# A change to a kernel

A Trainium2 kernel in raw Bass. Each change is traced through the code before it is run; then its result is given, and at the end why.

## The inputs

From the reference program:

~~~python
kernel_name = 'mk_perceiver_d2_seqx_r2_6d8007'
~~~

The reference program's inputs, by name, type and shape:

~~~text
x: float32 [32, 32, 512]
ctx_1024: float32 [32, 257, 512]
L0_xattn_Wq: float32 [512, 512]
L0_xattn_bq: float32 [512]
L0_xattn_Wk: float32 [512, 512]
L0_xattn_bk: float32 [512]
L0_xattn_Wv: float32 [512, 512]
L0_xattn_bv: float32 [512]
L0_attn_ln_gamma: float32 [512]
L0_attn_ln_beta: float32 [512]
L0_attn_w_qkv: float32 [3072, 512]
L0_attn_w_out: float32 [512, 1024]
L0_attn_b_out: float32 [512]
L0_ffn_gate_w: float32 [16, 512]
L0_ffn_gate_bias: float32 [16]
L0_ffn_w1: float32 [16, 256, 512]
L0_ffn_w2: float32 [16, 512, 256]
L0_ffn_w3: float32 [16, 256, 512]
L0_ffn_ws1: float32 [256, 512]
L0_ffn_ws2: float32 [512, 256]
L0_ffn_ws3: float32 [256, 512]
L1_xattn_W_Q: float32 [512, 512]
L1_xattn_b_Q: float32 [512]
L1_xattn_W_K: float32 [512, 512]
L1_xattn_b_K: float32 [512]
L1_xattn_W_V: float32 [512, 512]
L1_xattn_b_V: float32 [512]
L1_xattn_W_O: float32 [512, 512]
L1_xattn_b_O: float32 [512]
L1_attn_wq: float32 [512, 64]
L1_attn_wk: float32 [512, 64]
L1_attn_wv: float32 [512, 64]
L1_attn_fcq_w: float32 [64, 1024]
L1_attn_fcq_b: float32 [1024]
L1_attn_fck_w: float32 [64, 1024]
L1_attn_fck_b: float32 [1024]
L1_attn_fcv_w: float32 [64, 1024]
L1_attn_fcv_b: float32 [1024]
L1_attn_fco_w: float32 [1024, 512]
L1_attn_fco_b: float32 [512]
L1_ffn_w12: float32 [8, 2048, 512]
L1_ffn_w3: float32 [8, 512, 1024]
L1_ffn_gate_w: float32 [8, 512]
~~~

## The kernel

This version passes the check below. Parts that the changes do not touch are left out, as marked.

~~~python
from contextlib import ExitStack
import numpy as np
import concourse.bass as bass
from concourse import mybir
F32 = mybir.dt.float32
F32R = mybir.dt.float32r
U32 = mybir.dt.uint32
ALU = mybir.AluOpType
ACT = mybir.ActivationFunctionType
AX_X = mybir.AxisListType.X
P = 128
B, NQ, D = 32, 32, 512
S = 257
SE = 258
T = B * NQ
NT = T // P
SEQ = P // NQ
DC = D // P
HALF = 512
# ... lines 20 to 25 left out
XH, XD = 16, 32
UNIT = 6 * D
# ... lines 28 to 38 left out
        self.engine, self.sem, self.done, self.turn, self.k, self.per = engine, sem, 0, 0, 0, 0
    def enter(self, turn, per):
        self.turn, self.per, self.k = turn * per, per, 0
    def leave(self, turns):
        assert self.k == self.per, (self.k, self.per)
        self.done, self.turn, self.k, self.per = self.done + turns * self.per, 0, 0, 0
# ... lines 45 to 53 left out
    def take(self, *shape):
        n = int(np.prod(shape))
        at, self.at = self.at, self.at + n + n % 2
        assert self.at <= self.size, ("arena", self.at, self.size)
        ap = self.tensor[:, at:at + n]
        if len(shape) > 1:
            names = "abcd"[:len(shape)]
            ap = ap.rearrange(f"p ({' '.join(names)}) -> p {' '.join(names)}", **dict(zip(names, shape)))
        return ap
def routed_tiles(layer):
    return ((K0, K1)[layer] * T + (E0, E1)[layer] * (P - 1)) // P
def build(nc, d, out):
    with ExitStack() as ctx:
# ... lines 67 to 72 left out
        def gather_sem(name):
            return nc.alloc_semaphore(name=name)
        def free_semaphores():
            with nc.Block() as block:
                @block.sync
                def _(eng):
                    numbers = sorted(s.num for s in layer_sems)
# ... lines 80 to 88 left out
        ident = sb("ident", [P, P])
# ... lines 90 to 93 left out
        sorted_rows, y_scratch = ([nc.dram_tensor(f"e{layer}_{name}", [routed_tiles(layer) * P, D + extra * (K0, K1)[layer]],
                                                  F32, kind="Internal").ap() for layer in range(2)]
                                  for name, extra in (("sorted", 2), ("y_scratch", 0)))
        s_zeroed = [gather_sem(f"e{layer}_zeroed") for layer in range(2)]
        banks = ctx.enter_context(nc.psum_tensor("banks", [P, 8, 512], F32))
# ... lines 99 to 110 left out
        def layer_norm(tag, affine=None, ahead=None, keep=None):
# ... lines 112 to 132 left out
            with nc.Block() as block:
# ... lines 134 to 210 left out
                def _(eng):
                    for n in range(NT):
# ... lines 213 to 215 left out
                        for c in range(DC):
                            ins = pe.transpose(banks[:, n % L, c * P:(c + 1) * P], xn[n % LX][:, c * P:(c + 1) * P], ident[:])
# ... lines 218 to 241 left out
        def gain_loads(eng=None):
# ... lines 243 to 248 left out
        def cross_one_head():
# ... lines 250 to 280 left out
            def load_rows(eng, n, u):
                eng.dma_start(cl[u][0:SEQ, :], d["ctxLast"][bass.ds(SEQ * n, SEQ), :]).then_inc(s_cl[u], 16)
                for j in range(SEQ):
                    eng.dma_start(cn[u][j], d["ctx"][SEQ * n + j, 0:2 * P, :]
                                  .rearrange("(k p) e -> p k e", p=P)).then_inc(s_ctx[u][j], 16)
# ... lines 286 to 290 left out
            with nc.sbuf_tensor("ra_fold", [P, R_FOLD], F32R) as ra2:
# ... lines 292 to 294 left out
                with nc.Block() as block:
                    @block.sync
                    def _(eng):
# ... lines 298 to 304 left out
                        load_rows(eng, 0, 0)
# ... lines 306 to 308 left out
                    def _(eng):
                        pool.memset(ident[:], 0.0).then_inc(s_id, 1)
# ... lines 311 to 313 left out
                        pool.affine_select(out=ident[:], in_=ident[:], compare_op=ALU.not_equal, fill=1.0,
# ... lines 315 to 389 left out
                    def _(eng):
# ... lines 391 to 399 left out
                        for c in range(DC):
                            cols = slice(c * P, (c + 1) * P)
                            for k in range(DC):
                                ins = mm3(banks[:, MB + c, :], wq[0][:, k, cols], wq[1][:, k, cols], wk[0][:, k, :], wk[1][:, k, :],
                                          k == 0, k == DC - 1)
                            ins.then_inc(s_fold, 1)
                        def turn(n):
# ... lines 407 to 409 left out
                            for c in range(DC):
                                ins = pe.transpose(banks[:, n % L, c * P:(c + 1) * P], xn[n % L][:, c * P:(c + 1) * P], ident[:])
# ... lines 412 to 427 left out
            with nc.sbuf_tensor("fa_cross", [P, F_CROSS], F32) as fa2:
# ... lines 429 to 431 left out
                with nc.Block() as block:
                    @block.sync
                    def _(eng):
                        load_turned(eng, 1, 1)
                        load_rows(eng, 1, 1)
# ... lines 437 to 453 left out
                    def _(eng):
                        for j, (h, c) in enumerate(jobs):
                            cols, tok = slice(c * P, (c + 1) * P), slice(h * HALF, (h + 1) * HALF)
# ... lines 457 to 460 left out
                            for k in range(DC):
                                ins = mm3(banks[:, MB + j % 4, :], m[0][:, k, cols], m[1][:, k, cols], xh[:, k, tok], xl[:, k, tok],
# ... lines 463 to 478 left out
                with nc.Block() as block:
                    @block.sync
                    def _(eng):
                        gain_loads(eng)
                        with eng.Fori(0, NT // 2 - 1) as i:
                            for u in range(2):
# ... lines 485 to 488 left out
                                load_rows(eng, n + 2, u)
# ... lines 490 to 583 left out
                    def _(eng):
# ... lines 585 to 597 left out
                        def turn_p(n, u):
                            eng.wait_ge(s_last, n + 1)
                            eng.wait_ge(s_pt, n + 1)
                            for k in range(2):
                                pe.transpose(banks[:, 2 + u, k * P:(k + 1) * P], pr[u][:, k * P:(k + 1) * P], ident[:])
                            pe.transpose(banks[0:SEQ, 2 + u, 2 * P:3 * P], last[u], ident[:]).then_inc(s_tp, 1)
# ... lines 604 to 617 left out
                        def turn_a(n, u):
                            eng.wait_ge(s_a, n + 1 + LEAD)
                            eng.wait_ge(s_al, n + 1)
                            for c in range(DC):
                                ins = pe.transpose(banks[:, 6, c * P:(c + 1) * P], a[u][:, c * P:(c + 1) * P], ident[:])
# ... lines 623 to 779 left out
        def half_of_heads(tag, low_rank, hh, scale, HD, EC, bo, pb, mask, ss, bqc, bkc, rqk, rv, buffers, programs,
# ... lines 781 to 789 left out
            with nc.Block() as block:
# ... lines 791 to 824 left out
                def _(eng):
                    for j, (k, e, h) in enumerate(jobs):
                        if j >= NB:
                            eng.wait_ge(s_out, j - NB + 1)
                        cols, tok = slice(e * P, (e + 1) * P), slice(h * HALF, (h + 1) * HALF)
                        eng.wait_ge(s_w[0 if low_rank else k], 1)
                        if low_rank:
                            rows = slice(DH * k, DH * k + DH)
                            ins = mm3(banks[:, j % NB, :], wqk[0][rows, cols], wqk[1][rows, cols],
                                      rqk[0][rows, tok], rqk[1][rows, tok])
                        else:
                            w = (wq, wk)[k]
                            for c in range(DC):
                                ins = mm3(banks[:, j % NB, :], w[0][:, c, cols], w[1][:, c, cols], xh[:, c, tok],
# ... lines 839 to 862 left out
            with nc.Block() as block:
# ... lines 864 to 867 left out
                else:
                    @block.sync
                    def _(eng):
                        layer = int(low_rank)
                        for rows in (sorted_rows[layer], y_scratch[layer]):
                            wide = rows.rearrange("(j p) d -> p j d", p=P)
                            eng.dma_start(wide, zeros[:, 0:rows.shape[1]].unsqueeze(1)
                                          .to_broadcast(wide.shape)).then_inc(s_zeroed[layer], 16)
# ... lines 876 to 939 left out
                def _(eng):
                    links = Links(eng, s_links)
                    eng.sem_inc(s_xa, LEAD)
                    def shifted(n, u):
# ... lines 944 to 951 left out
                        else:
                            source = by_bank(ss[u])
                            links.link(dve.copy_predicated(source, by_bank(mask).bitcast(U32), bs))
# ... lines 955 to 1058 left out
        def both_halves(tag, scale, HD, EC, bo, pb, bqc, bkc, rqk, rv, q1k1, buffers, programs):
# ... lines 1060 to 1065 left out
            with nc.Block() as block:
# ... lines 1067 to 1090 left out
                def _(eng):
                    for j, (hh, k, e, h) in enumerate(jobs):
                        if j >= NB:
                            eng.wait_ge((s_out_v, s_out_a)[j % 2], (j - NB) // 2 + 1)
                        cols, tok = slice(e * P, (e + 1) * P), slice(h * HALF, (h + 1) * HALF)
                        rows = slice(DH * k, DH * k + DH)
                        eng.wait_ge(s_w[hh], 1)
                        mm3(banks[:, j % NB, :], wqk[hh][0][rows, cols], wqk[hh][1][rows, cols],
# ... lines 1099 to 1120 left out
            with nc.Block() as block:
                @block.sync
                def _(eng):
                    for rows in (sorted_rows[1], y_scratch[1]):
                        wide = rows.rearrange("(j p) d -> p j d", p=P)
                        eng.dma_start(wide, zeros[:, 0:rows.shape[1]].unsqueeze(1)
                                      .to_broadcast(wide.shape)).then_inc(s_zeroed[1], 16)
# ... lines 1128 to 1271 left out
                        output(s, u)
                    scores(0, 0)
                    scores(1, 1)
                    values(0, 0)
                    all_steps(pe, step)
        class Plan:
            def __init__(self, layer):
                self.layer, self.experts, self.choices = layer, (E0, E1)[layer], (K0, K1)[layer]
                self.routed = routed_tiles(layer)
                self.shared = NT if layer == 0 else 0
                self.units = U = (I0, I1)[layer] // P
                self.slots = (8, 12)[layer]
                self.groups, self.group = ((4, 2), (3, 4))[layer]
                assert self.groups * self.group == self.slots
                self.first = 1 if self.shared else 0
                self.ranks = self.experts + self.first
                self.offsets = U // self.group
                self.staged = S_ = (3, 2)[layer]
                f = self.area = Area(rest, REST)
                self.row = D + 2 * self.choices
                self.rows = f.take(NT, self.row)
                self.xn = [self.rows[:, n, 0:D] for n in range(NT)]
                self.weight = self.rows[:, :, D:D + self.choices].rearrange("p t k -> p k t")
                self.own_slot = self.rows[:, :, D + self.choices:self.row].rearrange("p t k -> p k t")
                self.staging = [f.take(3 * D) for _ in range(S_)]
                self.slot = f.take(self.choices, NT)
                self.number, self.slot_weight, self.stored = f.take(self.routed), f.take(self.routed), f.take(self.choices, 2)
                self.choice_end = f.take(self.choices)
                self.count = f.take(self.routed)
                self.offset = f.take(self.offsets, self.routed)
                E = self.experts
                self.end, self.expert = f.take(E), f.take(E)
                self.tiles, self.before, self.tri, self.ids = f.take(E), f.take(E), f.take(E, E), f.take(E)
                self.numbers, self.rank_offset = f.take(self.routed), f.take(self.offsets, E + 3)
                self.small = f.take(64)
# ... lines 1307 to 1313 stand in the diff
                return (e * self.offsets + q // self.group) % self.groups * self.group * UNIT + q % self.group * UNIT
            def raw(self, n):
                if n < self.preloaded:
                    return self.staging[n], self.s_ld[n], 16
                if n < self.slots:
                    return tails[self.place(n) // UNIT][:, 3 * D:UNIT], self.s_fill[n - self.preloaded], 16
                b, k = (n - self.slots) % self.staged, (n - self.slots) // self.staged
                return self.staging[b], self.s_ld[b], 16 * (k + 1 + (b < self.preloaded))
            def load_unit(self, eng, w, n, expert):
                dst, s_landed, _ = self.raw(n)
                eng.dma_start(dst, w[expert * self.units + n % self.units]).then_inc(s_landed, 16)
        def routing(tag, plan, norm, w):
            layer, E, K, J = plan.layer, plan.experts, plan.choices, plan.routed
            f, r = Area(temps, TEMPS), Area(temps_r, TEMPS_R)
            gate_high, gate_low, kept = r.take(DC, P), r.take(DC, P), r.take(NT, E)
            gate, gbias = f.take(DC, P), f.take(E)
            logits = f.take(T)
            lg, sc, sel, t1 = (f.take(NT, E) for _ in range(4))
            gt, eq = f.take(NT, E, E), f.take(NT, E, E)
            tri, tiles, before = plan.tri, plan.tiles, plan.before
            gm, gk = f.take(NT, G0), f.take(NT, G0)
            mx, sm, rank = f.take(NT), f.take(NT), f.take(NT, E)
            first_slot = f.take(NT, E)
            steps, need = f.take(NT), f.take(E, NT)
            choice_slot, choice_weight = f.take(K, NT, E), f.take(K, NT, E)
            sums, choice = [f.take(NT, 2 * E) for _ in range(2)], f.take(NT, E)
            slot = f.take(K, NT)
            s_ld, s_tri, s_clear, s_gate, s_mm, s_act, s_in, s_kept, s_links = (
                sem(f"{tag}_{n}") for n in ("gate", "earlier", "cleared", "gate_split", "products", "activated", "shifted",
                                            "kept", "links"))
            def compare(links, v, n, dst):
                a4, b4 = gt[:, :, 0:n, 0:n], eq[:, :, 0:n, 0:n]
                if n == E:
                    a4, b4 = gt, eq
                other = v.unsqueeze(2).to_broadcast([P, NT, n, n])
# ... lines 1349 to 1355 left out
            def load_gate(eng, _):
                if layer == 0:
                    eng.dma_start(gbias, d["L0_ffn_gate_bias"].partition_broadcast(P)).then_inc(s_ld, 16)
                eng.wait_ge(s_clear, 1)
                eng.dma_start(gate[:, :, 0:E], d["L0_ffn_gateT" if layer == 0 else "L1_ffn_gateT"]
# ... lines 1361 to 1363 left out
            def gate_highs(eng, which):
                if which:
                    eng.wait_ge(s_ld, 32 if layer == 0 else 16)
                    act.activation(gate_high, gate, ACT.Copy).then_inc(s_gate, 1)
            def gate_lows(eng, _):
                pool.memset(gate, 0.0).then_inc(s_clear, 1)
                eng.wait_ge(plan.s_zeroed, 32)
# ... lines 1371 to 1373 left out
                for i in range(plan.offsets):
                    for g in range(plan.groups):
                        e = next(e for e in range(plan.groups) if ((e + plan.first) * plan.offsets + i) % plan.groups == g)
                        pool.memset(plan.rank_offset[:, i, e::plan.groups], float(g * plan.group * UNIT))
# ... lines 1378 to 1388 left out
            with nc.Block() as block:
                @block.sync
                def _(eng):
                    eng.wait_ge(plan.s_zeroed, 32)
                @block.scalar
                def _(eng):
# ... lines 1395 to 1397 left out
                    if layer == 0:
# ... lines 1399 to 1405 left out
                def _(eng):
# ... lines 1407 to 1409 left out
                    if layer == 0:
# ... lines 1411 to 1427 left out
                    dve.tensor_scalar(kept, rank, float(K), None, ALU.is_lt).then_inc(s_kept, 1)
                    if layer == 0:
# ... lines 1430 to 1446 left out
                    for k in range(K):
# ... lines 1448 to 1461 left out
                    for k in range(K):
                        ins = dve.scalar_tensor_tensor(choice_slot[:, k, :, :], choice, k - FEW, first_slot, ALU.is_equal, ALU.mult)
                    links.link(ins)
                    links.link(dve.reduce_sum(slot, choice_slot, AX_X))
                    dve.tensor_copy(plan.own_slot, slot)
                    dve.tensor_copy(plan.slot.bitcast(U32), slot)
                @block.tensor
                def _(eng):
# ... lines 1470 to 1472 left out
                        for c in range(DC):
                            ins = mm3(banks[:, 4 + h, :], gate_high[:, c, :], gate_low[:, c, :], xh[:, c, tok],
                                      xl[:, c, tok], c == 0, c == DC - 1)
                    ins.then_inc(s_mm, 1)
                    eng.wait_ge(s_act, 1)
                    for t in range(NT):
                        ins = pe.transpose(banks[:, 0, t * E:(t + 1) * E], logits[0:E, t * P:(t + 1) * P], ident[0:E, 0:E])
                    ins.then_inc(s_mm, 1)
                    eng.wait_ge(s_kept, 1)
                    before_own = banks[:, 1, 0:NT * E].rearrange("p (t e) -> p t e", e=E)
                    for t in range(NT):
                        pe.matmul(banks[:, 2, 0:E], ones[:], kept[:, t, :], start=t == 0, stop=t == NT - 1)
                    pe.matmul(before_own, earlier[:], kept, start=True, stop=False)
                    for t in reversed(range(NT - 1)):
                        ins = pe.matmul(before_own[:, t + 1:NT, :], ones[:], kept[:, t:t + 1, :]
                                        .to_broadcast([P, NT - 1 - t, E]), start=False, stop=t == 0)
                    ins.then_inc(s_mm, 1)
        def experts(tag, plan, w, to=None):
            STAGED = plan.staged
            U, R, K, FIRST_TILES = plan.units, plan.slots, plan.choices, plan.shared
            M = U // 2
            E, J = plan.experts, plan.routed
            units = U * plan.ranks
            y_dram = y_scratch[plan.layer]
            tiles = [("shared", t) for t in range(plan.shared)] + [("routed", j) for j in range(plan.routed)]
            TILES = len(tiles)
            f = plan.area
            sg, hf = f.take(2, P), f.take(2, P)
            table = f.take(2)
            r = Area(rest_r, REST_R)
            hh_, hl = r.take(2, P), r.take(2, P)
            if not plan.shared:
                f = Area(rest, REST)
            t = Area(rest, REST, f.at) if plan.shared else plan.area
            some, rank, end, nonempty, rank_end = (t.take(E) for _ in range(5))
# ... lines 1508 to 1514 stand in the diff
                sem(f"{tag}_{n}") for n in ("w_high", "w_split", "h_products", "silu", "h", "h_turned", "h_high", "h_low", "y",
                                            "y_kept", "y_added", "began", "turned", "x_high", "x_low", "pool_links"))
            START = U if plan.shared else 6
            s_ready = sem(f"{tag}_weights_ready")
            s_pair, s_tables, s_table_links = (sem(f"{tag}_{n}") for n in ("pool_high", "tables", "table_links"))
            HB, YB, XB, TB = 0, 2, 4, 6
            s_got = [gather_sem(f"{tag}_y_rows{t}") for t in range(NT)]
            s_mine, s_weighed = sem(f"{tag}_slot_weights"), sem(f"{tag}_slots_weighed")
            def ring(n):
                at = plan.place(n)
                return weights[:, at:at + 3 * D], weights[:, at + 3 * D:at + UNIT]
            def rows_at(i, m):
                ahead = i + 2 if M == 1 else i + 1
                first = M == 1 and i + 1 < TILES and kind_of(i) == "shared" and kind_of(i + 1) == "routed"
                if first:
                    return [0, 1]
                if m != (0 if M == 1 else 1) or ahead >= TILES or tiles[ahead][0] != "routed":
                    return []
                return [tiles[ahead][1]] if M > 1 or kind_of(i) == "routed" else []
            def kind_of(i):
                return tiles[i][0]
            def units_at(n):
                first = 2 * (n - 2) if plan.shared else START + 2 * n
                return [k for k in range(first, first + 2) if START <= k < R]
            def routed_before(i):
                return sum(kind == "routed" for kind, _ in tiles[:i])
            def shared_before(i):
                return sum(kind == "shared" for kind, _ in tiles[:i])
            def y_rows(k, t):
                pool.indirect_dma_start(x[:, t, :], None, y_dram, bass.IndirectOffsetOnAxis(
                    ap=plan.slot.bitcast(U32)[:, k, t:t + 1], axis=0), compute_op=ALU.add).then_inc(s_got[t], 16)
            def wait_stored(eng):
                for u in range(2):
                    eng.wait_ge(s_stored[u], 16 * ((plan.routed + 1 - u) // 2))
            with nc.Block() as block:
                @block.sync
                def _(eng):
                    eng.wait_ge(s_tables, 1)
                    for n in range(plan.preloaded, units):
                        r = n // U - plan.first
                        if n % U == 0 and r < E:
                            e = eng.value_load(plan.expert.bitcast(U32)[0:1, r:r + 1], min_val=0, max_val=E - 1)
                        if n >= R + STAGED:
                            eng.wait_ge(s_split, n - STAGED + 1)
                        elif n >= R and n - R < plan.preloaded:
                            eng.wait_ge(s_split, n - R + 1)
                        plan.load_unit(eng, w, n, e if r < E else E)
                    if to is not None:
                        s_out = sem("x_stored")
                        for half in range(2):
                            own = slice(half * NT // 2, (half + 1) * NT // 2)
                            for t in range(NT)[own]:
                                eng.wait_ge(s_got[t], 16 * K)
                            eng.dma_start(to[:, own, :], x[:, own, :]).then_inc(s_out, 16)
# ... lines 1569 to 1578 stand in the diff
                    at = None
                    for n in range(R, units):
                        e, q = divmod(n - R, U)
                        hi, lo = ring(n)
                        raw, s_landed, count = plan.raw(n)
                        eng.wait_ge(s_landed, count)
                        if plan.shared and e == 0:
                            eng.wait_ge(s_y, U * FIRST_TILES + q + 1)
                        else:
                            if q == 0 or at is None:
                                at = eng.value_load(plan.end.bitcast(U32)[0:1, e - plan.first:e - plan.first + 1], min_val=0,
                                                    max_val=U * TILES)
                            eng.wait_ge(s_y, at + (q + 1))
                        eng.sem_inc(s_began, 1)
                        pool.tensor_copy(hi, raw).then_inc(s_pair, 1)
                        eng.wait_ge(s_pair, n - R + 1)
                        pool.tensor_tensor(lo, raw, hi.bitcast(F32), ALU.subtract).then_inc(s_split, 1)
                    if plan.shared:
                        eng.wait_ge(s_added, plan.shared)
                    for k in range(K):
                        for u in range(2):
                            last = eng.value_load(plan.stored.bitcast(U32)[0:1, k, u:u + 1], min_val=16, max_val=16 * J)
                            eng.wait_ge(s_stored[u], last)
                            eng.sem_inc(s_began, 1)
                        for t in range(NT):
                            if k:
                                eng.wait_ge(s_got[t], 16 * k)
                            y_rows(k, t)
                @block.scalar
                def _(eng):
                    def weights_high(n):
                        if n < R:
                            raw, s_landed, count = plan.raw(n)
# ... lines 1612 to 1618 stand in the diff
                            act.activation(gh[j % 2], chunks(banks[:, XB, :]), ACT.Copy).then_inc(s_xh, 1)
                            if j + 2 < plan.routed:
                                eng.wait_ge(s_weighed, j + 1)
                                load_rows(j + 2)
                    def keep_y(i):
                        kind, j = tiles[i]
                        if kind == "routed":
                            eng.wait_ge(s_y, U * i + 2 * U)
                            if j >= 2:
                                eng.wait_ge(s_stored[j % 2], 16 * (j // 2))
                            eng.wait_ge(s_weighed, j + 1)
                            act.activation(ys[j % 2], banks[:, YB + i % 2, :], ACT.Copy,
                                           scale=plan.slot_weight[:, j:j + 1]).then_inc(s_kept, 1)
                            eng.wait_ge(s_kept, j + 1)
                            eng.dma_start(y_dram.rearrange("(j p) d -> j p d", p=P)[j], ys[j % 2]).then_inc(s_stored[j % 2], 16)
                    def count(i):
                        kind, j = tiles[i]
                        if kind == "shared":
                            return 0
                        return eng.value_load(plan.count.bitcast(U32)[0:1, j:j + 1], min_val=0, max_val=U * (plan.ranks - 1))
                    def ready(m, needed):
                        eng.wait_ge(s_split, needed + (2 * m + 2))
# ... lines 1641 to 1649 stand in the diff
                    if not plan.shared:
                        first_rows()
                        rows_high(0)
                    needed = count(0)
                    ready(0, needed)
                    for i, (kind, j) in enumerate(tiles):
                        for m in range(M):
                            n = M * i + m
                            eng.wait_ge(s_h, n + 1)
                            if n:
                                eng.wait_ge(s_hf, n)
                            act.activation(sg, banks[:, HB + n % 2, :].rearrange("p (u k t) -> p u k t", u=2, k=2)[:, :, 0, :],
                                           ACT.Silu).then_inc(s_sg, 1)
# ... lines 1663 to 1668 stand in the diff
                                ahead = count(i + 1)
                            if m < M - 1:
                                ready(m + 1, needed)
                            elif i + 1 < TILES:
                                ready(0, ahead)
                            if m == 0 and i:
                                keep_y(i - 1)
                            for k in rows:
                                rows_high(k)
                        needed = ahead
                    keep_y(TILES - 1)
                    wait_stored(eng)
                @block.vector
                def _(eng):
                    def weights_low(n):
                        if n < R:
                            eng.wait_ge(s_hi, n + 1)
                            hi, lo = ring(n)
                            dve.tensor_tensor(lo, plan.raw(n)[0], hi.bitcast(F32), ALU.subtract).then_inc(s_split, 1)
                    links = Links(eng, s_table_links)
                    def expert_tables(eng):
                        links.link(dve.tensor_scalar(nonempty, plan.tiles, 0.0, None, ALU.is_gt))
                        square = [P, E, E]
                        links.link(dve.tensor_tensor(pairs, nonempty.unsqueeze(1).to_broadcast(square), plan.tri, ALU.mult))
                        dve.tensor_tensor(end, plan.before, plan.tiles, ALU.add)
                        links.link(dve.reduce_sum(rank, pairs, AX_X))
                        dve.tensor_copy(plan.choice_end, end[:, E - K:E])
                        links.link(dve.tensor_tensor(pairs, rank.unsqueeze(1).to_broadcast(square),
                                                     plan.ids.unsqueeze(2).to_broadcast(square), ALU.is_equal))
                        links.link(dve.tensor_tensor(pairs, pairs, nonempty.unsqueeze(1).to_broadcast(square), ALU.mult))
                        wide = chosen.rearrange("p j e -> p (j e)")[:, 0:E * E].rearrange("p (r e) -> p r e", r=E)
                        links.link(dve.tensor_tensor(wide, pairs, plan.ids.unsqueeze(1).to_broadcast(square), ALU.mult))
                        links.link(dve.reduce_sum(some, wide, AX_X))
                        links.link(dve.tensor_copy(plan.expert.bitcast(U32), some))
                        eng.sem_inc(s_tables, 1)
                    def tile_tables(eng):
                        square = [P, E, E]
                        wide = chosen.rearrange("p j e -> p (j e)")[:, 0:E * E].rearrange("p (r e) -> p r e", r=E)
                        links.link(dve.tensor_tensor(wide, pairs, end.unsqueeze(1).to_broadcast(square), ALU.mult))
                        dve.reduce_sum(rank_end, wide, AX_X)
                        links.link(dve.reduce_sum(number[:, 0:1], nonempty, AX_X))
                        links.link(dve.tensor_scalar(some, plan.ids, number[:, 0:1], float(J), ALU.is_equal, ALU.mult))
                        links.link(dve.tensor_tensor(rank_end, rank_end, some, ALU.add))
                        links.link(dve.tensor_scalar(rank_end, rank_end, float(FIRST_TILES), float(U), ALU.add, ALU.mult))
                        dve.tensor_copy(plan.end.bitcast(U32), rank_end)
                        links.link(dve.tensor_scalar(some, nonempty, -1.0, -FAR, ALU.add, ALU.mult))
                        links.link(dve.tensor_tensor(end, end, some, ALU.add))
                        shape = [P, J, E]
                        links.link(dve.tensor_tensor(tile_end, end.unsqueeze(1).to_broadcast(shape),
                                                     plan.numbers.unsqueeze(2).to_broadcast(shape), ALU.is_le))
                        links.link(dve.reduce_sum(tile_rank, tile_end, AX_X))
                        links.link(dve.tensor_scalar(tile_rank, tile_rank, float(E - 1), None, ALU.min))
                        links.link(dve.tensor_scalar(number, tile_rank, float(plan.first), float(U), ALU.add, ALU.mult))
                        dve.tensor_copy(plan.count.bitcast(U32), number)
                        links.link(dve.tensor_tensor(tile_end, tile_rank.unsqueeze(2).to_broadcast(shape),
                                                     plan.ids.unsqueeze(1).to_broadcast(shape), ALU.is_equal))
                        for h in range(plan.offsets):
                            links.link(dve.tensor_tensor(chosen, tile_end,
                                                         plan.rank_offset[:, h, 0:E].unsqueeze(1).to_broadcast(shape), ALU.mult))
                            links.link(dve.reduce_sum(number, chosen, AX_X))
                            links.link(dve.tensor_copy(plan.offset.bitcast(U32)[:, h, :], number))
                        for u in range(2):
                            n = (J + 1 - u) // 2
                            wide = tile_end.rearrange("p j e -> p (j e)")[:, 0:K * n].rearrange("p (k j) -> p k j", k=K)
                            shape = [P, K, n]
                            links.link(dve.tensor_tensor(wide, plan.choice_end.unsqueeze(2).to_broadcast(shape),
                                                         plan.numbers[:, u::2].unsqueeze(1).to_broadcast(shape), ALU.is_gt))
                            links.link(dve.reduce_sum(rank[:, 0:K], wide, AX_X))
                            links.link(dve.tensor_scalar(some[:, 0:K], rank[:, 0:K], 16.0, None, ALU.mult))
                            links.link(dve.tensor_copy(plan.stored.bitcast(U32)[:, :, u], some[:, 0:K]))
                        eng.sem_inc(s_tables, 1)
                    def weigh_rows(j):
# ... lines 1741 to 1747 stand in the diff
                        dve.reduce_sum(plan.slot_weight[:, j:j + 1], mine[:, j % 2], AX_X).then_inc(s_weighed, 1)
                    def rows_low(j):
                        eng.wait_ge(s_xh, j + 1)
                        dve.tensor_tensor(gl[j % 2], chunks(banks[:, XB, :]), gh[j % 2].bitcast(F32),
                                          ALU.subtract).then_inc(s_xl, 1)
                    def add_shared(i):
                        kind, t = tiles[i]
                        if kind == "shared":
                            eng.wait_ge(s_y, U * i + 2 * U)
                            dve.tensor_tensor(x[:, t, :], banks[:, YB + i % 2, :], x[:, t, :], ALU.add).then_inc(s_added, 1)
                    if plan.shared:
                        for n in range(START):
                            weights_low(n)
                    expert_tables(eng)
                    if not plan.shared:
                        tile_tables(eng)
                        for n in range(START):
                            weights_low(n)
                        weigh_rows(0)
                        rows_low(0)
                    for i, (kind, j) in enumerate(tiles):
                        for m in range(M):
                            n = M * i + m
                            for k in rows_at(i, m):
                                weigh_rows(k)
                            eng.wait_ge(s_sg, n + 1)
                            if n:
                                eng.wait_ge(s_ht, n)
                            up3 = banks[:, HB + n % 2, :].rearrange("p (u k t) -> p u k t", u=2, k=2)[:, :, 1, :]
                            dve.tensor_tensor(hf, up3, sg, ALU.mult).then_inc(s_hf, 1)
                            eng.wait_ge(s_ht, n + 1)
                            if n:
                                eng.wait_ge(s_y, U + 2 * n)
                            turned = banks[:, TB, 0:2 * P].rearrange("p (u t) -> p u t", u=2)
                            dve.tensor_copy(hh_, turned).then_inc(s_hh, 1)
                            eng.wait_ge(s_hh, n + 1)
                            dve.tensor_tensor(hl, turned, hh_.bitcast(F32), ALU.subtract).then_inc(s_hl, 1)
                            for k in rows_at(i, m):
                                rows_low(k)
                            if m == 0 and i:
                                add_shared(i - 1)
                            for k in units_at(n):
                                weights_low(k)
                            if plan.shared and n == 0:
                                tile_tables(eng)
                    if plan.layer == 0:
                        for t in range(NT):
                            eng.wait_ge(s_got[t], 16 * K)
                            dve.bn_stats(stats[:, t, :], x[:, t, :])
                @block.tensor
                def _(eng):
                    eng.sem_inc(s_y, U)
                    def turn(j):
                        eng.wait_ge(s_rows[j % 2], 16 * (j // 2 + 1))
                        if j:
# ... lines 1803 to 1809 stand in the diff
                            kind, j = tiles[i]
                            if kind == "shared":
                                self.at = [h % plan.groups * plan.group * UNIT for h in range(plan.offsets)]
                            else:
                                self.at, self.tile = [], j
                        def load(self):
                            if len(self.at) < plan.offsets:
                                self.at.append(eng.value_load(plan.offset.bitcast(U32)[0:1, len(self.at), self.tile:self.tile + 1],
                                                              min_val=0, max_val=(plan.groups - 1) * plan.group * UNIT))
                        def pair(self, m, low, at):
                            base, start = self.at[2 * m // plan.group], 2 * m % plan.group * UNIT
                            two = (weights[:, base + start:base + start + 2 * UNIT] if isinstance(base, int)
                                   else weights[:, bass.ds(base + start, 2 * UNIT)])
                            at += low * 3 * D
                            return two.rearrange("p (u n) -> p u n", u=2)[:, :, at:at + 2 * P]
                        def part(self, q, low, at, n):
                            base = self.at[q // plan.group]
                            start = q % plan.group * UNIT + low * 3 * D + at
                            if isinstance(base, int):
                                return weights[:, base + start:base + start + n]
                            return weights[:, bass.ds(base + start, n)]
                    def up(i, m, wt, which):
                        kind, j = tiles[i]
                        n = M * i + m
                        if 0 in which:
                            if m == 0 and kind == "routed":
                                eng.wait_ge(s_xl, j + 1)
                            if n >= 2:
                                eng.wait_ge(s_hf, n - 1)
                            eng.wait_ge(s_ready, n + 1)
                        for c in which:
                            if kind == "routed":
                                a, b = gh[j % 2][:, c, :], gl[j % 2][:, c, :]
                            else:
                                tok = slice(j * P, (j + 1) * P)
                                a, b = xh[:, c, tok], xl[:, c, tok]
# ... lines 1846 to 1849 left out
                    def turn_h(n):
# ... lines 1851 to 1853 left out
                        for u in range(2):
                            ins = pe.transpose(banks[:, TB, u * P:(u + 1) * P], hf[:, u, :], ident[:])
                        ins.then_inc(s_ht, 1)
                    def down(i, m, wt):
                        eng.wait_ge(s_hl, M * i + m + 1)
                        if m == 0 and i >= 2:
                            if tiles[i - 2][0] == "routed":
# ... lines 1861 to 1869 left out
                    def load_offsets(i, m):
                        if M == 1:
                            if i + 2 < TILES and kind_of(i) == kind_of(i + 2) == "routed":
# ... lines 1873 to 1875 left out
                    if not plan.shared:
# ... lines 1877 to 1907 left out
        def cross_heads():
# ... lines 1909 to 1931 left out
            with nc.Block() as block:
# ... lines 1933 to 1965 left out
                def _(eng):
                    eng.wait_ge(s_b, 96)
                    for j, job in enumerate(jobs):
                        eng.wait_ge(s_mm, j + 1)
                        if job is None:
                            dve.reduce_sum(diag, ident[:].rearrange("p (h q) -> p q h", h=4), AX_X)
# ... lines 1972 to 1979 left out
                def _(eng):
                    eng.wait_ge(s_w[0], 1)
                    for j, job in enumerate(jobs):
# ... lines 1983 to 1991 left out
                        else:
                            e, h = job
                            cols, tok = slice(e * P, (e + 1) * P), slice(h * HALF, (h + 1) * HALF)
                            for c in range(DC):
                                ins = mm3(banks[:, j % NB, :], wq[0][:, c, cols], wq[1][:, c, cols], xh[:, c, tok],
# ... lines 1997 to 2018 left out
            with nc.Block() as block:
# ... lines 2020 to 2157 left out
                def _(eng):
# ... lines 2159 to 2162 left out
                    def keys_values(m, u, before=None):
# ... lines 2164 to 2167 left out
                        for e in range(DC):
                            if e >= 2:
                                eng.wait_ge(s_k, DC * m + (e - 1))
                            cols = slice(e * P, (e + 1) * P)
                            for c in range(DC):
                                ins = mm3(banks[:, e % 2, 0:SE], wk[0][:, c, cols], wk[1][:, c, cols], cx[u][0][:, c, :],
# ... lines 2174 to 2197 left out
                    def turn(g, j, after):
# ... lines 2199 to 2203 left out
                        for k in range(2):
                            for c in range(DC):
                                ins = pe.transpose(banks[:, (T0, T1)[k], c * P:(c + 1) * P],
                                                   pr[u][:, c, k * P:(k + 1) * P], ident[:])
# ... lines 2208 to 2213 left out
                    def p_v(g, j):
# ... lines 2215 to 2218 left out
                        for i in range(DC):
                            for k in range(2):
                                for c in range(DC):
                                    own, cols = slice(XD * c, XD * c + XD), slice(i * P + XD * c, i * P + XD * c + XD)
                                    ins = pe.matmul(banks[own, T1, i * NQ:(i + 1) * NQ], v[u][:, k, cols], pt[:, k, cols],
# ... lines 2224 to 2250 left out
        for part in ("AB", "C", "DE", "F"):
            if not set(part) & set(d.get("stages", "ABCDEF")):
                continue
            with ExitStack() as stack:
                def area(name, shape, dt=F32):
                    return stack.enter_context(nc.sbuf_tensor(f"{name}_{part}", shape, dt))
                if part in ("C", "F"):
                    REST = (48, 35)[part == "F"] * 256
                    tails = None
# ... lines 2260 to 2269 left out
                    with nc.sbuf_tensor(f"weights_{part}", [P, plan.slots * UNIT], F32R) as weights:
                        pass
                    tails = [area(f"tail{n}", [P, UNIT]) for n in range(plan.slots)]
# ... lines 2273 to 2303 left out
def layouts(i):
    def t(w):
        return np.swapaxes(w, -1, -2)
    def units(up1, up2, down):
# ... lines 2308 to 2310 left out
        both = np.stack([up(up1), up(up2)], axis=3).reshape(-1, P, 2 * D)
        return np.ascontiguousarray(np.concatenate([both, dn], axis=2))
    ctx = i["ctx_1024"]
    a = {
# ... lines 2315 to 2327 left out
        "L1_attn_w64": np.concatenate([i["L1_attn_wq"], i["L1_attn_wk"], i["L1_attn_wv"], i["L1_attn_wv"]], axis=1),
# ... lines 2329 to 2356 left out
~~~

## The check

Each version is built for the chip and then run in the instruction-level simulator with its race detector on. The run must end, and the outputs must be finite and agree with the reference within bounds. A version can fail by a data race, a semaphore race, a deadlock, NaN or inf, wrong values, a read of memory that it has not written, or a refusal by the build. The simulator fills memory that was never written with NaN and refuses most reads of bytes that still belong to an earlier tile.

## Change 1, to the kernel above

~~~diff
--- before.py
+++ after.py
@@ -1307,7 +1307,8 @@
                 self.preloaded = self.first * U
                 self.s_ld = [sem(f"e{layer}_loaded{b}") for b in range(S_)]
                 self.s_fill = [sem(f"e{layer}_filled{n}") for n in range(self.preloaded, self.slots)]
-                self.s_zeroed, self.s_scattered = s_zeroed[layer], gather_sem(f"e{layer}_scattered")
+                self.s_zeroed = s_zeroed[layer]
+                self.s_scattered = [gather_sem(f"e{layer}_scattered{k}") for k in range(self.choices)]
                 self.sorted = sorted_rows[layer]
             def place(self, n):
                 e, q = divmod(n, self.units)
@@ -1508,7 +1509,10 @@
             pairs, tile_end, chosen = t.take(E, E), t.take(J, E), t.take(J, E)
             tile_rank, number = t.take(J), t.take(J)
             xt, ys = ([f.take(n) for _ in range(2)] for n in (plan.row, D))
-            mine = f.take(2, K)
+            mine = (f if plan.shared else t).take(2, K)
+            ahead_row = None if plan.shared else tails[plan.place(R - 1) // UNIT][:, 0:plan.row]
+            def row_of(j):
+                return ahead_row if j == 0 and not plan.shared else xt[j % 2]
             gh, gl = ([r.take(DC, P) for _ in range(2)] for _ in range(2))
             s_rows, s_stored = ([sem(f"{tag}_{n}{u}") for u in range(2)] for n in ("rows", "stored"))
             (s_hi, s_split, s_h, s_sg, s_hf, s_ht, s_hh, s_hl, s_y, s_kept, s_added, s_began, s_turned, s_xh, s_xl, s_links) = (
@@ -1569,10 +1573,10 @@
                         eng.wait_ge(s_out, 32)
                 @block.gpsimd
                 def _(eng):
-                    for t in range(NT):
-                        for k in range(K):
+                    for k in range(K):
+                        for t in range(NT):
                             pool.indirect_dma_start(plan.sorted, bass.IndirectOffsetOnAxis(
-                                ap=plan.slot.bitcast(U32)[:, k, t:t + 1], axis=0), plan.rows[:, t, :], None).then_inc(plan.s_scattered, 16)
+                                ap=plan.slot.bitcast(U32)[:, k, t:t + 1], axis=0), plan.rows[:, t, :], None).then_inc(plan.s_scattered[k], 16)
                     eng.wait_ge(s_tables, 2)
                     eng.wait_ge(s_split, R)
                     eng.sem_inc(s_began, 1)
@@ -1612,7 +1616,9 @@
                             eng.wait_ge(s_landed, count)
                             act.activation(ring(n)[0], raw, ACT.Copy).then_inc(s_hi, 1)
                     def load_rows(j):
-                        eng.dma_start(xt[j % 2], plan.sorted[j * P:(j + 1) * P, :]).then_inc(s_rows[j % 2], 16)
+                        if j < K:
+                            eng.wait_ge(plan.s_scattered[j], 16 * NT)
+                        eng.dma_start(row_of(j), plan.sorted[j * P:(j + 1) * P, :]).then_inc(s_rows[j % 2], 16)
                     def rows_high(j):
                         if j < plan.routed:
                             eng.wait_ge(s_turned, j + 1)
@@ -1641,9 +1647,9 @@
                         eng.sem_inc(s_ready, 1)
                     def first_rows():
                         eng.wait_ge(s_tables, 2)
-                        eng.wait_ge(plan.s_scattered, 16 * K * NT)
                         load_rows(0)
-                        load_rows(1)
+                        if plan.shared:
+                            load_rows(1)
                     act.activation(table[:, 0:1], epst[:], ACT.Silu)
                     for n in range(START):
                         weights_high(n)
@@ -1663,6 +1669,8 @@
                             for k in units_at(n):
                                 weights_high(k)
                             rows = rows_at(i, m)
+                            if n == 0 and not plan.shared:
+                                load_rows(1)
                             if plan.shared and 0 in rows:
                                 first_rows()
                             if m == 0 and i + 1 < TILES:
@@ -1741,7 +1749,7 @@
                         eng.wait_ge(s_rows[j % 2], 16 * (j // 2 + 1))
                         if j >= 2:
                             eng.wait_ge(s_weighed, j - 1)
-                        row = xt[j % 2]
+                        row = row_of(j)
                         dve.scalar_tensor_tensor(mine[:, j % 2], row[:, D + K:D + 2 * K], plan.number[:, j:j + 1], row[:, D:D + K],
                                                  ALU.is_equal, ALU.mult).then_inc(s_mine, 1)
                         eng.wait_ge(s_mine, j + 1)
@@ -1803,7 +1811,7 @@
                             eng.wait_ge(s_xl, j)
                         for c in range(DC):
                             cols = slice(c * P, (c + 1) * P)
-                            ins = pe.transpose(banks[:, XB, cols], xt[j % 2][:, cols], ident[:])
+                            ins = pe.transpose(banks[:, XB, cols], row_of(j)[:, cols], ident[:])
                         ins.then_inc(s_turned, 1)
                     class Weights:
                         def __init__(self, i):
~~~

### Trace

1. The hunks in order.
- Plan: `s_scattered` becomes a list, one semaphore per choice.
- experts buffers: `mine` comes from `t` when there are no shared tiles. `ahead_row` is the first `plan.row` floats of the tail for slot `place(R - 1)`. `row_of(0)` returns it in layer 1.
- gpsimd: the scatter loops swap to choice outside and tile inside. Each scatter increments `s_scattered[k]`.
- `load_rows(j)`: waits `s_scattered[j] >= 16 * NT` if `j < K`, and writes `row_of(j)`.
- `first_rows`: the full wait `16 * K * NT` goes. `load_rows(1)` stays only for the shared layer.
- ACT loop: layer 1 calls `load_rows(1)` at n == 0.
- `weigh_rows` and `turn` read `row_of(j)`.

2. Semaphore counts. NT = 1024 / 128 = 8. Each `s_scattered[k]` receives 8 increments of 16, so it ends at 128 = 16 * NT. The wait asks for exactly that full total, so no partial DMA count can satisfy it early. The Trainium skill's page on DMA warns about several DMAs in flight on one semaphore. Only the full sum is used here, so the counts themselves hold.

3. Is it enough for tile j to have choices 0..j? The printed `plan.choice_end` is `end[:, E - K:E]`, so choice k is apparently the k-th chosen expert in ascending order. Tile 0 belongs to the first nonempty expert, which can only be choice 0. Tile j belongs to an expert of rank at most j, so it needs choices 0..j. That argument requires the waits to accumulate on the issuing engine in the order j = 0, 1, 2 and so on. Left-out lines build `choice`, but the stored table uses the same ordering.

4. Layer 0 order on ACT. `first_rows` calls `load_rows(0)` and then `load_rows(1)`. `rows_high(0)` then reaches `load_rows(2)`, `rows_high(1)` reaches `load_rows(3)`, and so on. By load j, the waits for 0..min(j, K-1) have passed. `f` continues `plan.area` there, so `xt` does not cover `plan.rows`. Layer 0 is sound on the printed lines.

5. Layer 1 memory. `plan.rows` is the first take in `Area(rest, REST)`: floats 0 to 8 * row. In experts, `if not plan.shared: f = Area(rest, REST)` restarts at offset 0. `xt, ys` are then its first takes.
- xt[0] covers floats 0 to row, which is exactly `plan.rows[:, 0, :]`.
- xt[1] covers `plan.rows[:, 1, :]`.
- ys[0] and ys[1] cover rows 2 and 3 approximately.

Those are the sources of the scatters. Every choice k reads `plan.rows[:, t, :]` for each t, so xt[0] may be written only after all K scatters of t = 0. The old wait of `16 * K * NT` gave that.

6. `ahead_row`. Layer 1 has R = 12. Raw units below `slots` land in `tails[...][:, 3 * D:UNIT]`, while `ahead_row` uses floats 0 to row, below 1536, so a landing fill does not touch it. The hi half of that slot is first written by `weights_high(11)`. `units_at(n)` gives 6, 7 at n = 0, then 8, 9, then 10, 11 at n = 2. By then ACT has waited `s_h >= 1`. Product 0 waits `s_xl >= 1`, which DVE issues after `weigh_rows(0)` passed `s_mine >= 1`. The transposes of `turn(0)` are covered by `s_turned >= 1` in `rows_high(0)`. This buffer's reuse is ordered.

7. `mine` now lies beyond the tables in `t`, clear of `plan.rows`. It grows that area by 2 * K floats. Its reads and writes keep the `s_mine` and `s_weighed` waits.

8. Layer 1 order on ACT in the prologue:
- `first_rows()`: waits `s_tables >= 2`, then `load_rows(0)` waits `s_scattered[0] >= 128` and writes `ahead_row`.
- `rows_high(0)`: waits `s_turned >= 1`, runs the activation from bank XB, then `if j + 2 < plan.routed: eng.wait_ge(s_weighed, j + 1); load_rows(j + 2)`.

The next load is therefore j = 2, before the loop begins. `load_rows(1)` comes only at n == 0 of the loop. The order is 0, 2, 1, so the accumulation of step 3 does not hold.

9. Which scatter waits cover `load_rows(2)`? The value of K1 stands in a left-out line, so both cases are taken.
- K1 = 2: `j < K` is false, so there is no scatter wait at all. Only `s_scattered[0]` has been awaited. The DMA writes xt[0] = `plan.rows[:, 0, :]`, while the scatter k = 1, t = 0 may still read it.
- K1 >= 3: the wait is on `s_scattered[2]`. Nothing awaits `s_scattered[1]`.
- K1 = 1 would be clean, but then splitting by choice has no purpose.

The same load reads rows 256..383 of `plan.sorted`. These can hold choice 1 rows, a second unordered pair in DRAM.

10. Could another chain close it? `s_turned` comes from PE after `s_rows[0] >= 16`, and `s_weighed` comes from DVE after the same semaphore. Both trace back to `load_rows(0)` and `s_scattered[0]`. `s_tables` is raised by DVE, which waits on no scatter. `s_hi` and the landing semaphores concern weights. gpsimd issues the scatters and goes on; its later `s_split` increments do not signal scatter completion, and the prologue awaits none of them. `ready(0, needed)` comes after the load. Nothing closes the question.

11. `load_rows(1)` at n == 0 waits `s_scattered[1] >= 128` before writing xt[1]. For K1 = 2 it is ordered with all scatters, but it is issued after load 2 and cannot protect it. `weigh_rows(1)` runs at m == 1, after that issue point. Nothing shows a deadlock, and no operand looks illegal.

12. Weighing: the fault is `load_rows(2)` issued from `rows_high(0)` in layer 1. It overwrites the scatter source of choice 1 with no wait on that choice, on every schedule, if K1 = 2. Stale or wrong rows would depend on timing, whereas the missing order does not. The race detector is expected to report it first.

Verdict before the run: it fails with a data race (chance of passing: 5 in 100).

### Result

The version failed with a data race.

~~~text
RaceCondition: Single-core race (core 0)
READ(e1_sorted) without proper synchronization with prior op WRITE(e1_sorted) that updates e1_scattered1 to 32, but this READ only waited on e1_scattered1 >= 0 since its last clear or decrement (9 increments before that are not counted). Both are SDMA packets (numbered per (queue, engine) ring, over the whole run, in the order their producers registered them): prior is packet #73 on SWDGE queue 0 (qPoolDynamic) engine 14; current is packets on HWDGE queue of Activation (qActDynamicHW) engines 0,1,2,3,4,5,6,7,8,9,10,11,12,13,14,15 (#98 on engine 0): different DMA queues, and nothing but a waite [cut]
Prior Instruction I-17867 :  PL DMACopy out=[dt.float32@e1_sorted_set:[[516, 2944], [1, 516]]] in=[dt.float32@rest_F_set+516:[[8960, 128], [1, 516]], dt.uint32@rest_F_set+7209:[[8960, 128], [1, 1]], R[Pool_last_index_17865]] queue=qPoolDynamic mode=Copy oob_is_err=True cce_op=AluOpType.bypass single_packet=False ant_dge_precooked=False  update:S[e1_scattered1]+=16
Current Instruction I-18489 : ACT DMACopy wait:S[eb_slots_weighed]>=1 out=[dt.float32@rest_F_set:[[8960, 128], [1, 516]]] in=[dt.float32@e1_sorted_set+132096:[[516, 128], [1, 516]]] queue=qActDynamicHW mode=Copy oob_is_err=True cce_op=AluOpType.bypass single_packet=False ant_dge_precooked=True  update:S[eb_rows0]+=16
~~~

## Trying a fix

Steps 8 and 9 found it. The cut message shows K1 = 2 (516 = 512 + 2 * 2) and offset 132096 = 256 * 516, so `load_rows(2)`, against a choice 1 scatter. It needs `s_scattered[1]` awaited first; issuing it after the deferred `load_rows(1)` keeps the early start.

~~~diff
--- before.py
+++ after.py
@@ -1624,5 +1624,5 @@
                             eng.wait_ge(s_turned, j + 1)
                             act.activation(gh[j % 2], chunks(banks[:, XB, :]), ACT.Copy).then_inc(s_xh, 1)
-                            if j + 2 < plan.routed:
+                            if j + 2 < plan.routed and (j or plan.shared):
                                 eng.wait_ge(s_weighed, j + 1)
                                 load_rows(j + 2)
@@ -1672,4 +1672,6 @@
                             if n == 0 and not plan.shared:
                                 load_rows(1)
+                                eng.wait_ge(s_weighed, 1)
+                                load_rows(2)
                             if plan.shared and 0 in rows:
                                 first_rows()
~~~

Layer 1 now loads 0, 1, 2, so both scatter totals of 128 are awaited before xt[0] or rows 256 to 383 are touched. The kept `s_weighed` wait precedes load 2 and `weights_high(11)`; the total of `s_rows[0]` is unchanged. Scatters do not depend on product 0, so no new deadlock shows. The remaining risk is a fault over `ahead_row` or in left-out PE lines that the first stop hid. Chance of passing: 85 in 100.

The patched version passed the check.

The run confirms that loads 0, 1, 2 in layer 1 leave no fault the check reports; the patched version was not run on a chip. The patch cures the fault: load 2 now follows both scatter waits. It keeps the early load 0 and gives up issuing load 2 in the prologue, ahead of product 0. Waiting for choices 0 to j inside `load_rows` is another place to mend, but there the prologue would wait for choice 1.

## Why change 1 failed

The rule is in the Trainium skill's DMA page: DMAs on different queues are unordered, and only the full completion semaphore shows that data has landed. Before the change, `first_rows` waited for `16 * K * NT`, the scatters of every choice, ahead of any load, so the order of later loads did not matter.

A chip could read stale rows of `plan.sorted`. By the code, the same load also overwrites `plan.rows[:, 0, :]`, which choice 1's first scatter reads. The message does not name that pair, and the failing version was not run on a chip.

The trace in hindsight. The forecast of a data race was right. Steps 8 and 9 decided it, with the load order 0, 2, 1 and no scatter wait for j = 2. Step 12, however, rests on the overwrite of the scatter source and expects the detector to report the missing order there, while the message names the pair in DRAM that step 9 gives second.

Step 9 left K1 open because its line is left out; the message settles it as the K1 = 2 branch. The destination at offset 0 of the area confirms step 5's placement of `xt[0]`.

Step 3 rested partly on left-out lines for the order of choices, with which the passing run is consistent. The patched version does not have the overwrite of the scatter source either, since load 2 follows the wait on `s_scattered[1]`.

To carry over. When one full DMA wait is split into per-part waits that later loads inherit from earlier ones on the same engine, list the loads in true issue order, including those made inside helpers. Check each load, also one that has a wait of its own, against every part that writes its source or reads its destination.
